# Edge loop of the GNN kernel: layout of the window sums in PSUM, and pacing of the row gathers between Pool and TensorE

A Trainium2 kernel in raw Bass, reviewed for correctness before it was run.

## The reference

~~~python
import numpy as np
import jax
import jax.numpy as jnp
def _softmax(x, axis=-1):
    return jax.nn.softmax(x, axis=axis)
def _gelu(x):
    return jax.nn.gelu(x, approximate=True)
def _silu(x):
    return jax.nn.silu(x)
def _sigmoid(x):
    return jax.nn.sigmoid(x)
def _layernorm(x, axis=-1, eps=1e-05):
    m = jnp.mean(x, axis=axis, keepdims=True)
    v = jnp.var(x, axis=axis, keepdims=True)
    return (x - m) / jnp.sqrt(v + eps)
def _scatter_add(tgt, idx, src, axis=0):
    return tgt.at[idx].add(src)
def _segment_sum(src, seg, n):
    return jax.ops.segment_sum(src, seg, n)
kernel_name = 'mk_gnn_resnorm_d1_gnn_r8_602edb'
def setup_inputs(seed: int=0):
    np.random.seed(seed)
    _w = jnp.asarray
    def _rec_inputs():
        import jax
        import jax.numpy as jnp
        _gk = jax.random.key(seed)
        x = -0.0003713 + 1 * jax.random.normal(jax.random.fold_in(_gk, 1), (6250, 128), jnp.float32)
        _s = jax.random.randint(jax.random.fold_in(_gk, 2), (50000,), 0, 6250, jnp.int32)
        _d = jax.random.randint(jax.random.fold_in(_gk, 3), (50000,), 0, 6250, jnp.int32)
        _loop = jnp.arange(6250, dtype=jnp.int32)
        src = jnp.concatenate([_s, _d, _loop])
        dst = jnp.concatenate([_d, _s, _loop])
        _o = jnp.argsort(dst, stable=True)
        src = src[_o]
        dst = dst[_o]
        edge_attr_64 = 0.000102155 + 1.00015 * jax.random.normal(jax.random.fold_in(_gk, 11), (106250, 64), jnp.float32)
        edge_weight = jax.random.uniform(jax.random.fold_in(_gk, 13), (106250,), jnp.float32, 0.0, 0.999999)
        return (x, src, dst, edge_attr_64, edge_weight)
    x, src, dst, edge_attr_64, edge_weight = _rec_inputs()
    def _L0_gnn_setup():
        import jax, jax.numpy as jnp
        import numpy as np
        N_NODES = 12500
        N_EDGES = 62500
        IN_CH = 128
        EDGE_CH = 64
        def _glorot(key, shape):
            fan_in, fan_out = (shape[0], shape[1])
            lim = (6.0 / (fan_in + fan_out)) ** 0.5
            return jax.random.uniform(key, shape, jnp.float32, -lim, lim)
        key = jax.random.key(seed)
        ks = jax.random.split(key, 14)
        x = jax.random.normal(ks[0], (N_NODES, IN_CH), jnp.float32)
        edge_index = jax.random.randint(ks[1], (2, N_EDGES), 0, N_NODES, jnp.int64)
        edge_attr = jax.random.normal(ks[2], (N_EDGES, EDGE_CH), jnp.float32)
        timestamps = jax.random.uniform(ks[3], (N_EDGES,), jnp.float32)
        We1 = _glorot(ks[4], (EDGE_CH, 2 * EDGE_CH))
        be1 = jnp.zeros((2 * EDGE_CH,), jnp.float32)
        We2 = _glorot(ks[5], (2 * EDGE_CH, IN_CH))
        be2 = jnp.zeros((IN_CH,), jnp.float32)
        Wt = _glorot(ks[6], (1, IN_CH))
        bt = jnp.zeros((IN_CH,), jnp.float32)
        Wn1 = _glorot(ks[7], (2 * IN_CH, IN_CH))
        bn1 = jnp.zeros((IN_CH,), jnp.float32)
        Wn2 = _glorot(ks[8], (IN_CH, IN_CH))
        bn2 = jnp.zeros((IN_CH,), jnp.float32)
        return {'x': x, 'edge_index': edge_index, 'edge_attr': edge_attr, 'timestamps': timestamps, 'We1': We1, 'be1': be1, 'We2': We2, 'be2': be2, 'Wt': Wt, 'bt': bt, 'Wn1': Wn1, 'bn1': bn1, 'Wn2': Wn2, 'bn2': bn2}
    _L0_gnn_all = _L0_gnn_setup()
    _L0_gnn_in = {k: v for k, v in _L0_gnn_all.items() if k in ('We1', 'be1', 'We2', 'be2', 'Wt', 'bt', 'Wn1', 'bn1', 'Wn2', 'bn2')}
    del _L0_gnn_all
    return {'x': x, 'src': src, 'dst': dst, 'edge_attr_64': edge_attr_64, 'edge_weight': edge_weight, 'L0_gnn_We1': _L0_gnn_in['We1'], 'L0_gnn_be1': _L0_gnn_in['be1'], 'L0_gnn_We2': _L0_gnn_in['We2'], 'L0_gnn_be2': _L0_gnn_in['be2'], 'L0_gnn_Wt': _L0_gnn_in['Wt'], 'L0_gnn_bt': _L0_gnn_in['bt'], 'L0_gnn_Wn1': _L0_gnn_in['Wn1'], 'L0_gnn_bn1': _L0_gnn_in['bn1'], 'L0_gnn_Wn2': _L0_gnn_in['Wn2'], 'L0_gnn_bn2': _L0_gnn_in['bn2']}
def reference(x, src, dst, edge_attr_64, edge_weight, L0_gnn_We1, L0_gnn_be1, L0_gnn_We2, L0_gnn_be2, L0_gnn_Wt, L0_gnn_bt, L0_gnn_Wn1, L0_gnn_bn1, L0_gnn_Wn2, L0_gnn_bn2):
    import jax
    import jax.numpy as jnp
    def _L0_gnn_ref(x, edge_index, edge_attr, timestamps, We1, be1, We2, be2, Wt, bt, Wn1, bn1, Wn2, bn2):
        import jax, jax.numpy as jnp
        import numpy as np
        N_NODES = 12500
        N_EDGES = 62500
        IN_CH = 128
        EDGE_CH = 64
        def _glorot(key, shape):
            fan_in, fan_out = (shape[0], shape[1])
            lim = (6.0 / (fan_in + fan_out)) ** 0.5
            return jax.random.uniform(key, shape, jnp.float32, -lim, lim)
        ts = timestamps[:, None]
        ef = jax.nn.relu(edge_attr @ We1 + be1) @ We2 + be2
        tw = jax.nn.sigmoid(ts @ Wt + bt)
        ef = ef * tw
        row, col = (edge_index[0], edge_index[1])
        combined = jnp.concatenate([x[row], ef], axis=1)
        msg = jax.nn.relu(combined @ Wn1 + bn1) @ Wn2 + bn2
        out = jax.ops.segment_sum(msg, col, num_segments=x.shape[0])
        return out + x
    edge_index = jnp.stack([src, dst])
    x = _layernorm(x + _L0_gnn_ref(x, edge_index, edge_attr_64, edge_weight, L0_gnn_We1, L0_gnn_be1, L0_gnn_We2, L0_gnn_be2, L0_gnn_Wt, L0_gnn_bt, L0_gnn_Wn1, L0_gnn_bn1, L0_gnn_Wn2, L0_gnn_bn2), axis=-1)
    return x
_drawn_inputs = setup_inputs
def setup_inputs(seed=0):
    import zlib
    import numpy as np
    out = dict(_drawn_inputs(seed))
    spreads = {'L0_gnn_be1': (0.0, 0.1),
     'L0_gnn_be2': (0.0, 0.1),
     'L0_gnn_bt': (0.0, 0.678),
     'L0_gnn_bn1': (0.0, 0.1),
     'L0_gnn_bn2': (0.0, 0.1)}
    factors = {'edge_weight': 8.0, 'L0_gnn_Wt': 7.903}
    for name, (base, spread) in spreads.items():
        noise = np.random.default_rng([zlib.crc32(name.encode()), seed]).standard_normal(out[name].shape)
        drawn = base * np.exp(spread * noise) if base else spread * noise
        out[name] = jnp.asarray(drawn.astype(out[name].dtype))
    for name, factor in factors.items():
        out[name] = (out[name] * factor).astype(out[name].dtype)
    return out
~~~

## The kernel before

This version passed the check below.

Parts that the change does not touch are left out, as marked.

~~~python
from contextlib import ExitStack
import concourse.bass as bass
from concourse import mybir
ALU = mybir.AluOpType
ACT = mybir.ActivationFunctionType
AX_X = mybir.AxisListType.X
F32 = mybir.dt.float32
BF16 = mybir.dt.bfloat16
I32 = mybir.dt.int32
DVE_ENGINE = mybir.EngineType.DVE
PE_ENGINE = mybir.EngineType.PE
ACT_ENGINE = mybir.EngineType.Activation
P = 128
TILES = 4
GE = TILES * P
SG = 4
SE = SG * GE
W = 64
EPS = 1e-5
NEWTON = 3
NEWTON_START = 0x5f375a86
RSTD_STEPS = 3 + 3 * NEWTON
BT = 4
XCH = 2
RING = 4
PAIR = 2
PE2 = PAIR * GE
EF_LAG, MSG_LAG, H_LAG, SUM_LAG, ADD_LAG, SUPER_LAG = 1, 2, 3, 3, 4, 6
RAW, RAW_BEFORE = 8, 4
ORDER = [0, 2, 1, 3]
SRC_AT = 7
def gnn_kernel(nc, x, src, dst, edge_attr, edge_weight, We1, be1, We2, be2, Wt, bt, Wn1, bn1, Wn2, bn2, out):
    N, C = x.shape
    E, F = edge_attr.shape
    SUPERS = 1 + E // SE
    G = SUPERS * SG
    SHARED = SUPERS * SE - E
    PAIRS = G // PAIR
    BODY = 4
    SLOTS = PAIR * BODY
    TURNS = SUPERS // 2
    SPAN_TABLES = 4
    SUFFIX_STEPS = next(n for n in range(16) if 1 << n >= SUPERS)
    STEPS = PAIRS + SUPER_LAG - 1
    ROWS = [P, G - P]
    BN = BT * P
    FULL = N // BN
    LAST = N - FULL * BN
    BLOCKS = [(P, BT)] * FULL + [(LAST, 1)]
    CHUNKS = FULL // XCH
    JOBS = BLOCKS + [(P, BT)] * RAW_BEFORE
    ZERO = -(-(N + W) // len(BLOCKS))
    assert C == P and F == 64 and E % SE and SUPERS % 2 == 0 and P < G <= 2 * P
    assert FULL % XCH == 0 and 0 < LAST <= P and 0 < SHARED <= GE
    assert TILES * C == BT * C and BT * C == BN and RAW == 2 * SG == SLOTS and RAW_BEFORE == SG
    table = nc.dram_tensor("node_table", (N, C), F32).ap()
    spans_dram = nc.dram_tensor("spans_dram", (G, 2), I32).ap()
    with ExitStack() as ctx:
        def sb(name, shape, dt=F32):
            return ctx.enter_context(nc.sbuf_tensor(name, shape, dt))
        def psum(name, shape):
            return ctx.enter_context(nc.psum_tensor(name, shape, F32))
        def sem(name):
            return ctx.enter_context(nc.semaphore(name))
# ... lines 65 to 74 left out
        staged_own = sb("staged_own", [P, 3, BT * C])
        raw_own = sb("raw_own", [P, RAW - RAW_BEFORE, GE])
        acc = sb("acc", [P, 2, N + W])
        sums, counts = acc[:, 0, :], acc[:, 1, :]
# ... lines 79 to 83 left out
        src_e = sb("src_e", [P, G, TILES], I32)
        raw_e = sb("raw_e", [P, RAW, TILES], I32)
        dst_e = sb("dst_e", [P, G, TILES])
        dst_more = sb("dst_more", [P, TILES])
# ... lines 88 to 95 left out
        eaT = sb("eaT", [P, 2, PAIR * 2 * P])
        h1 = sb("h1", [P, 2, PE2])
        tw = sb("tw", [P, 2, PE2])
        efw = sb("efw", [P, 2, PE2])
        gathered = sb("gathered", [P, SLOTS, GE])
        h = sb("h", [P, SLOTS, GE])
        onehot = sb("onehot", [P, 2, PAIR * TILES, W])
        onehot_more = sb("onehot_more", [P, TILES, W])
        found = sb("found", [P, BODY, PAIR, 2, W])
        hits_more = sb("hits_more", [P, W])
        ids_f = h[:, 0:4, :].rearrange("p (a b) e -> p a b e", a=2)
        table_sb = ([h1[:, b // 2, b % 2 * GE:(b % 2 + 1) * GE] for b in range(RING)] + [tw[:, 0, 0:GE]]
                    + [gathered[:, b, :] for b in range(SLOTS)])
        raw_rows = ([h[:, SLOTS - RAW_BEFORE + g, :] for g in range(RAW_BEFORE)]
                    + [raw_own[:, g, :] for g in range(RAW - RAW_BEFORE)])
        raw_pairs = [h[:, 4:6, :], h[:, 6:8, :], raw_own[:, 0:2, :], raw_own[:, 2:4, :]]
        xT = efw[:, :, :].rearrange("p a (b t n) -> p (a b) t n", b=2, t=BT)
        staged_sums, staged_counts = staged_own[:, 0, :], staged_own[:, 1, :]
        y_rows = staged_own[:, 2, :].rearrange("p (t c) -> p t c", c=C)
        psH = psum("psH", [P, 2, GE])
        psT = psum("psT", [P, PAIR * 2 * P])
        psS = psum("psS", [P, 512])
        psE = psum("psE", [P, 2, GE])
        psM = psum("psM", [P, PAIR, GE])
        pair_sums = psS[:, 0:PAIR * W].rearrange("p (q w) -> p q w", q=PAIR)
        y_ps = psS[:, PAIR * W:PAIR * W + 2 * C]
        last_sums = [psS[:, 0:W], psT[:, 0:W]]
        xT_banks = [psT[:, :], psS[:, :]]
        table_banks = [psE[:, 0, :], psE[:, 1, :], psM[:, 0, :], psM[:, 1, :]]
        end_banks = [psM[:, 0, 0:C], psE[:, 1, 0:C], psH[:, 0, 0:C], psH[:, 1, 0:C]]
        ids_banks = [[psH[:, 0, :], psH[:, 1, :]], [psM[:, 0, :], psM[:, 1, :]]]
        raw_bank = psS[:, :]
        raw_xT = onehot[:, 1, :, :].rearrange("p t w -> p (t w)")
        wn1_in, weights_in, late_in, src_in, dst_in = (
            sem(n) for n in ("wn1_in", "weights_in", "late_in", "src_in", "dst_in"))
        x_in = [sem(f"x_in{i}") for i in range(CHUNKS + 1)]
        table_out = [sem(f"table_out{i}") for i in range(3)]
        span_out, spans_in = sem("span_out"), sem("spans_in")
        ea_in = [sem(f"ea_in{i}") for i in range(2)]
        ew_in = [sem(f"ew_in{i}") for i in range(2)]
        raw_e_in = [sem(f"raw_e_in{i}") for i in range(3)]
        raw_in = [sem(f"raw_in{i}") for i in range(RAW)]
        gather_in = [sem(f"gather_in{i}") for i in range(BODY)]
        last_gather_in = [sem(f"last_gather_in{i}") for i in range(1 + TILES)]
        y_out = sem("y_out")
        ident_ready, zero_ready, window_ids_ready, tables_zero = (
            sem(n) for n in ("ident_ready", "zero_ready", "window_ids_ready", "tables_zero"))
        xT_ps, xT_ready, table_ps, table_ready = (sem(n) for n in ("xT_ps", "xT_ready", "table_ps", "table_ready"))
        raw_xT_ps, raw_xT_ready, raw_ps, raw_ready = (
# ... lines 145 to 189 left out
        def wait(eng, semaphore, value):
            if not (isinstance(value, int) and value <= 0):
                eng.wait_ge(semaphore, value)
        def wait_table(eng):
            for r, n in enumerate((RING, RING, len(BLOCKS) - 2 * RING)):
                eng.wait_ge(table_out[r], 16 * n)
        def live(i, k, lag):
            return not isinstance(i, int) or 0 <= i * BODY + k - lag < PAIRS
        def upto(n):
            return min(n, PAIRS) if isinstance(n, int) else n
        def super_at(i, k):
            return i * 2 + (k - SUPER_LAG) // 2
        def super_live(i, k):
            return k % 2 == 0 and (not isinstance(i, int) or 0 <= super_at(i, k) < SUPERS)
        def super_place(k):
            return (k - SUPER_LAG) * PAIR % SLOTS
        checked = {}
        def straight_line(eng, step, finish):
            for s in range(STEPS):
                if s == BODY:
                    eng.wait_ge(spans_ready, SPAN_TABLES)
                    eng.nop(nofuse=True)
                step(s // BODY, s % BODY)
                finish(s // BODY, s % BODY)
        def main_loop(eng, engine, step, finish, end, held):
# ... lines 215 to 218 left out
            eng.wait_ge(spans_ready, SPAN_TABLES)
            eng.nop(nofuse=True)
            most = nc.values_load(widest_all[0:1, 0:1], engines=(engine,), min_val=0, max_val=N - 1)
            with eng.If(most < W):
                for s in range(BODY, STEPS):
                    step(s // BODY, s % BODY)
                    finish(s // BODY, s % BODY)
                eng.nop(nofuse=True)
                end()
            with eng.Else():
# ... lines 229 to 240 left out
                for s in range(PAIRS, STEPS):
                    step(s // BODY, s % BODY)
                    finish(s // BODY, s % BODY)
                eng.nop(nofuse=True)
                end()
        STAGE, TILE, Y, SCALE, ROWS_AT = 0, 1, 3, 0, 1
# ... lines 247 to 279 left out
        N_WEIGHTS = len(loads_act) + len(loads_sp)
# ... lines 281 to 334 left out
            sp.wait_ge(last.y_done, 1)
            sp.dma_start(out_last, x_sb[0:LAST, FULL, 0:C]).then_inc(y_out, 16)
        @block.gpsimd
        def _(pool):
            pool.memset(ident[:, :], 0.0).then_inc(ident_ready, 1)
            pool.wait_ge(ident_ready, 1)
            pool.affine_select(out=ident[:, :], in_=ident[:, :], compare_op=ALU.not_equal, fill=1.0,
                               base=0, pattern=[[-1, P]], channel_multiplier=1).then_inc(ident_ready, 1)
            pool.iota(window_ids[:, :], pattern=[[1, W]], base=0, channel_multiplier=0,
                      allow_small_or_imprecise_dtypes=True).then_inc(window_ids_ready, 1)
            pool.memset(zero_c[:, :], 0.0).then_inc(zero_ready, 1)
            def gather_rows(to, rows, index, landed):
                pool.indirect_dma_start(to, None, rows, bass.IndirectOffsetOnAxis(index, 0)).then_inc(landed, 16)
            for g in range(RAW):
                if g % 2 == 0 and g <= SG:
                    pool.wait_ge(raw_e_in[g // 2], 16)
                for t in range(TILES):
                    gather_rows(raw_rows[g][:, t * C:(t + 1) * C], x, raw_e[:, g, ORDER[t]:ORDER[t] + 1], raw_in[g])
            pool.wait_ge(src_e_ready, 2)
            wait_table(pool)
            for p in range(RAW // PAIR, PAIRS):
                if p >= RAW // PAIR + BODY:
                    pool.wait_ge(pre_ready, p - (BODY - 1))
                    pool.nop(nofuse=True)
                if p > RAW // PAIR:
                    pool.wait_ge(gather_in[(p - 1) % BODY], (p - 1) // BODY * (16 * TILES * PAIR))
                    pool.nop(nofuse=True)
                for q in range(PAIR):
                    for t in range(TILES):
                        if p < PAIRS - 1:
                            landed = gather_in[p % BODY]
                        else:
                            landed = last_gather_in[0 if q == 0 else 1 + t]
                        gather_rows(gathered[:, p % BODY * PAIR + q, t * C:(t + 1) * C], table,
                                    src_e[:, p * PAIR + q, t:t + 1], landed)
        @block.scalar
        def _(act):
            for to, of in loads_first:
                act.dma_start(to, of).then_inc(wn1_in, 16)
            for to, of in loads_act:
                act.dma_start(to, of).then_inc(weights_in, 16)
            act.wait_ge(zero_ready, 1)
            nc.scalar.activation(shift[:, 0:1], zero_c[:, :], ACT.Sigmoid).then_inc(full.y_done, 1)
            def zero_counts(b):
                at = slice(b * ZERO, min(N + W, (b + 1) * ZERO))
                nc.scalar.activation(counts[:, at], zero_c[:, :].to_broadcast([P, at.stop - at.start]), ACT.Copy)\
                    .then_inc(tables_zero, 1)
            for b, (rows, n) in enumerate(JOBS):
                act.wait_ge(xT_ps, b + 1)
                wait(act, table_ps, b - (RING - 1))
                nc.scalar.activation(xT[:, b % RING, 0:n, 0:rows],
# ... lines 386 to 391 left out
            def copy_sums(g, k):
                act.wait_ge(sum_ps, g + 1)
                nc.scalar.activation(found[:, k % BODY, :, 0, :], pair_sums, ACT.Copy).then_inc(sums_ready, 1)
            def copy_last_sums(q):
                act.wait_ge(sum_ps, PAIRS + q)
# ... lines 397 to 413 left out
            def step(i, k):
# ... lines 415 to 430 left out
                if live(i, k, 0):
                    act.wait_ge(eaT_ps, s + 1)
                    nc.scalar.activation(eaT[:, k % 2, :], psT[:, :], ACT.Copy).then_inc(eaT_ready, 1)
                if s < RAW - RAW_BEFORE - 1:
                    copy_raw(s)
                if s == 0:
# ... lines 437 to 440 left out
                if live(i, k, 0):
# ... lines 442 to 446 left out
                    if s:
                        relu_h1(s)
                if s == RAW - RAW_BEFORE - 2:
                    copy_raw(s + 1)
            def weigh(s):
# ... lines 452 to 463 left out
            def copy_tiles(t):
                nc.scalar.activation(y_rows[:, t:t + 2, :].rearrange("p t c -> p (t c)"), y_ps, ACT.Copy)\
                    .then_inc(y_copied, 1)
            def make_rows(room, b, tiles):
                act.wait_ge(room.shift_ready, b + 1)
                act.nop(nofuse=True)
                for t in tiles:
                    nc.scalar.activation(room.x_at(b, t, 1).rearrange("p a c -> p (a c)"), room.y[:, t, :],
                                         ACT.Identity, bias=shift[:, t:t + 1], scale=rstd[:, t:t + 1])\
# ... lines 473 to 492 left out
            act.wait_ge(y_out, 16 * (FULL + 1))
        @block.tensor
        def _(pe):
            def transpose_ids(a, b):
                rows = ids_f[0:ROWS[b], a, b, :].rearrange("g (p j) -> g j p", j=TILES)
                for q, j in enumerate(ORDER):
                    mm = nc.tensor.transpose(ids_banks[a][b][:, q * P:q * P + ROWS[b]], rows[:, j, :],
                                             ident[0:ROWS[b], 0:ROWS[b]])
                mm.then_inc((src_ps, dst_ps)[a], 1)
            def transpose_x(b):
                rows, n = JOBS[b]
# ... lines 504 to 509 left out
                for q in range(n):
                    mm = nc.tensor.transpose(xT_banks[b % 2][:, q * P:q * P + rows],
                                             of[:, q * C:(q + 1) * C], ident[0:rows, 0:rows])
                mm.then_inc(xT_ps, 1)
            def multiply_x(b):
                rows, n = JOBS[b]
                pe.wait_ge(xT_ready, b + 1)
                wait(pe, table_ready, b - 3)
                for q in range(n):
                    mm = nc.tensor.matmul(table_banks[b % 4][0:rows, q * P:(q + 1) * P], xT[:, b % RING, q, 0:rows],
                                          wn1[:, 0, :], start=True, stop=True)
                mm.then_inc(table_ps, 1)
            pe.wait_ge(ident_ready, 2)
            for b in range(2):
# ... lines 524 to 541 left out
            def more_windows(m, s, k, wide):
                with pe.If(wide >= W):
                    wait(pe, efw_ready, upto(s - EF_LAG))
                    if isinstance(m, int) and m == SUPERS - 1:
                        pe.wait_ge(last_h, 1 + TILES)
                    else:
                        pe.wait_ge(h_ready, s - (SUPER_LAG - 2))
                    for q in range(SG):
                        lo, hi = span_of(PE_ENGINE, m * SG + q)
                        with pe.If(hi - lo >= W):
                            with pe.Fori(lo + W, hi + 1, W):
                                pe.reg_add(windows, windows, 1)
                                n = pe.snap(windows, min_val=1)
                                pe.wait_ge(more_onehot, n)
                                for t in range(TILES):
                                    mm = nc.tensor.matmul(psE[:, 0, 0:W],
                                                          h[:, super_place(k) + q, t * C:(t + 1) * C],
                                                          onehot_more[:, t, :], start=(t == 0), stop=(t == TILES - 1))
                                mm.then_inc(more_sum, 1)
                                pe.wait_ge(more_added, n)
            def multiply_tile(rows, room, at, bank):
                nc.tensor.matmul(bank, room.sums[:, at], wn2[:, :], start=True, stop=False)
                return nc.tensor.matmul(bank, room.counts[:, at], bn2_all[:, :], start=False, stop=True)
            def node_tiles(b, t):
                if t == 0:
                    pe.wait_ge(staged, b * 2 + 2)
                    pe.nop(nofuse=True)
                for q in range(2):
                    mm = multiply_tile(P, full, slice((t + q) * P, (t + q + 1) * P), y_ps[:, q * C:(q + 1) * C])
                if t + 2 == BT:
                    mm.then_inc(full.y_ps, 1)
            def add_up(to, k, q, t):
                return nc.tensor.matmul(to, h[:, (k - SUM_LAG) % BODY * PAIR + q, t * C:(t + 1) * C],
                                        onehot[:, (k - SUM_LAG) % 2, q * TILES + t, :],
                                        start=(t == 0), stop=(t == TILES - 1))
            def step(i, k):
                s = i * BODY + k
                if checked[PE_ENGINE] and super_live(i, k):
                    more_windows(super_at(i, k), s, k, widest_of(PE_ENGINE, super_at(i, k)))
                raw = isinstance(i, int) and i == 0
                if k == TILE and not (isinstance(i, int) and not 1 <= i < TURNS):
                    low["now"] = lowest_of(PE_ENGINE, i)
                if raw and k == 3:
                    raw_product(3)
                    pe.wait_ge(late_in, 32)
                if live(i, k, 0):
                    wait(pe, eaT_ready, s)
                    if k % 2 == 0:
                        pe.wait_ge(ea_in[k // 2], i * 16 + 16)
                    for q in range(PAIR):
                        for a in range(2):
                            mm = nc.tensor.transpose(psT[:, (a * PAIR + q) * P:(a * PAIR + q + 1) * P],
                                                     ea[k // 2][:, k % 2 * PAIR + q, a * P:(a + 1) * P], ident[:, :])
                    mm.then_inc(eaT_ps, 1)
                if raw and k < 3:
                    raw_transposes(k)
                if raw and k == 0:
                    pe.wait_ge(dst_moved, 2)
                    pe.wait_ge(table_ready, len(JOBS) - 1)
                    for r in range(2):
                        transpose_ids(1, r)
                late_sums = isinstance(i, int) and s in (SUM_LAG, PAIRS + 1)
                if not late_sums:
                    sums_step(i, k, s)
                if live(i, k, MSG_LAG):
                    g = s - MSG_LAG
                    if isinstance(i, int) and g == PAIRS - 1:
                        pe.wait_ge(pre_ready, PAIRS - 1)
                    if raw and k == MSG_LAG:
                        pe.wait_ge(dst_e_ready, 2)
                    pe.wait_ge(efw_ready, g + 1)
                    for q in range(PAIR):
                        for t in range(TILES):
                            of = slice((t * PAIR + q) * P, (t * PAIR + q + 1) * P)
                            mm = nc.tensor.matmul(psM[:, q, t * P:(t + 1) * P], efw[:, (k - MSG_LAG) % 2, of],
                                                  wn1[:, 1, :], start=True, stop=True)
                    mm.then_inc(msg_ps, 1)
                if raw and k == SUM_LAG:
                    pe.wait_ge(raw_ready, RAW - RAW_BEFORE)
                if late_sums:
                    sums_step(i, k, s)
                if live(i, k, 0):
                    pe.wait_ge(eaT_ready, s + 1)
                    if raw and k == 0:
                        pe.wait_ge(src_e_ready, 2)
                    for a in range(2):
                        mm = nc.tensor.matmul(psH[:, a, :], we1[a * F:(a + 1) * F, :],
                                              eaT[a * F:(a + 1) * F, k % 2, :], start=True, stop=True)
                    mm.then_inc(h1_ps, 1)
                if raw and k in (0, 2):
                    raw_product(k)
                if live(i, k, EF_LAG):
                    if raw and k == EF_LAG:
                        pe.wait_ge(table_ready, len(JOBS))
                        pe.wait_ge(h1_ready, 1)
                    if isinstance(i, int) and s - EF_LAG == PAIRS - 1:
                        pe.wait_ge(h1_ready, PAIRS)
                    for r in range(2):
                        mm = nc.tensor.matmul(psE[:, r, :], we2[:, :], h1[:, (k - EF_LAG) % 2, r * GE:(r + 1) * GE],
                                              start=True, stop=True)
                    mm.then_inc(ef_ps, 1)
                if raw and k == 1:
                    raw_product(1)
                if raw and k == 2:
                    raw_transposes(3)
            def sums_step(i, k, s):
                if live(i, k, SUM_LAG) and not (isinstance(i, int) and s - SUM_LAG == PAIRS - 1):
                    pe.wait_ge(h_ready, s - SUM_LAG + 1)
                if TILE <= k < TILE + BT // 2 and not (isinstance(i, int) and not 1 <= i < TURNS):
                    finish_one(pe, blocks, low["now"], lambda b: node_tiles(b, (k - TILE) * 2), k > TILE)
                if live(i, k, SUM_LAG):
                    g = s - SUM_LAG
                    if isinstance(i, int) and g == PAIRS - 1:
                        sum_last(k)
                    else:
                        for q in range(PAIR):
                            for t in range(TILES):
                                mm = add_up(pair_sums[:, q, :], k, q, t)
                        mm.then_inc(sum_ps, 1)
            def sum_last(k):
                pe.wait_ge(sums_ready, PAIRS - 1)
                for q in range(PAIR):
                    for t in range(TILES):
                        pe.wait_ge(last_h, 1 if q == 0 else 2 + t)
                        mm = add_up(last_sums[q], k, q, t)
                    mm.then_inc(sum_ps, 1)
                    if q == 0 and not checked[PE_ENGINE]:
                        multiply_counts()
            def multiply_counts():
                pe.wait_ge(last_counted, 2 * PAIR)
                nc.tensor.matmul(last.bank[0:LAST, 0:C], counts[:, FULL * BN:N], bn2_all[:, :], start=True, stop=False)
                b = pe.snap(blocks, min_val=0, max_val=FULL)
                with pe.If(b < FULL):
                    b = pe.snap(blocks, min_val=0, max_val=FULL - 1)
                    pe.wait_ge(staged, b * 2 + 1)
                    pe.nop(nofuse=True)
                    for t in range(BT):
                        nc.tensor.matmul(end_banks[t], staged_counts[:, t * P:(t + 1) * P], bn2_all[:, :],
                                         start=True, stop=False)
            def raw_transposes(n):
                pe.wait_ge(raw_in[RAW_BEFORE + n], 16 * TILES)
                wait(pe, raw_ready, n)
                for q in range(TILES):
                    mm = nc.tensor.transpose(raw_bank[:, q * P:(q + 1) * P],
                                             raw_rows[RAW_BEFORE + n][:, q * C:(q + 1) * C], ident[:, :])
                mm.then_inc(raw_xT_ps, 1)
            def raw_product(n):
                pe.wait_ge(raw_xT_ready, n + 1)
                for q in range(TILES):
                    mm = nc.tensor.matmul(raw_bank[:, q * P:(q + 1) * P], raw_xT[:, q * P:(q + 1) * P],
                                          wn1[:, 0, :], start=True, stop=True)
                mm.then_inc(raw_ps, 1)
            def finish(i, k):
                pass
            def finish_all(b):
                pe.wait_ge(staged, b * 2 + 2)
                pe.nop(nofuse=True)
                for q in range(BT):
                    at = slice(q * P, (q + 1) * P)
                    mm = multiply_tile(P, full, at, full.bank[:, at])
                mm.then_inc(full.y_ps, 1)
            def end():
                if checked[PE_ENGINE]:
                    multiply_counts()
                pe.wait_ge(last_pre, 1 + TILES)
                pe.wait_ge(acc_added, G)
                nc.tensor.matmul(last.bank[0:LAST, 0:C], sums[:, FULL * BN:N], wn2[:, :], start=False, stop=True)\
                    .then_inc(last.y_ps, 1)
                b = pe.snap(blocks, min_val=0, max_val=FULL)
                with pe.If(b < FULL):
                    b = pe.snap(blocks, min_val=0, max_val=FULL - 1)
                    pe.wait_ge(staged, b * 2 + 2)
                    pe.nop(nofuse=True)
                    for t in range(BT):
                        nc.tensor.matmul(end_banks[t], staged_sums[:, t * P:(t + 1) * P], wn2[:, :],
                                         start=False, stop=True).then_inc(end_ps if t < BT - 1 else full.y_ps, 1)
                    with pe.If(b < FULL - 1):
# ... lines 719 to 723 left out
        def _(dve):
# ... lines 725 to 804 left out
            def find_hits(to, dst_at):
                tiles = to.shape[1]
                return nc.vector.tensor_tensor(
                    to, window_ids[:, :].rearrange("p (a w) -> p a w", a=1).to_broadcast([P, tiles, W]),
                    dst_at.rearrange("p (t a) -> p t a", a=1).to_broadcast([P, tiles, W]), ALU.is_equal)
            def add_tiles(to, hot):
                return nc.vector.tensor_reduce(to, hot.rearrange("p t w -> p w t"), AX_X, ALU.add)
            def add_at(to, lo, what):
                at = to[:, bass.ds(lo, W)]
# ... lines 814 to 817 left out
            def more_windows(m, s, wide):
                with dve.If(wide >= W):
                    dve.wait_ge(acc_added, upto(s - ADD_LAG) * PAIR)
                    if isinstance(s, int) and s > PAIRS + 1:
                        dve.wait_ge(last_counted, 2 * PAIR)
                    for q in range(SG):
                        lo, hi = span_of(DVE_ENGINE, m * SG + q)
                        with dve.If(hi - lo >= W):
# ... lines 826 to 828 left out
                            dve.wait_ge(more_first, dve.snap(wide_groups, min_val=1))
                            dve.nop(nofuse=True)
                            with dve.Fori(lo + W, hi + 1, W) as at:
                                dve.reg_add(windows, windows, 1)
# ... lines 833 to 846 left out
            def make_pre(to, of, rows):
                return nc.vector.tensor_tensor(to, of, rows, ALU.add)
            def hot(g, k, q):
                find_hits(onehot[:, (k - MSG_LAG) % 2, q * TILES:(q + 1) * TILES, :],
                          dst_e[:, bass.ds(g * PAIR + q, 1), :].rearrange("p a t -> p (a t)")).then_inc(onehot_ready, 1)
            def hits(g, k):
                dve.wait_ge(onehot_ready, (g + 1) * PAIR)
                nc.vector.tensor_reduce(
                    found[:, (k - MSG_LAG) % BODY, :, 1, :],
                    onehot[:, (k - MSG_LAG) % 2, :, :].rearrange("p (q t) w -> p q w t", q=PAIR), AX_X, ALU.add)\
                    .then_inc(hits_ready, 1)
            def second_layer(g, k):
# ... lines 859 to 863 left out
            def pre(g, i, k):
                place = (k - MSG_LAG) % BODY
                at = slice(place * PAIR, (place + 1) * PAIR)
                dve.wait_ge(msg_ps, g + 1)
                if isinstance(g, int) and g < RAW // PAIR:
                    rows = raw_pairs[g]
                    if g < RAW_BEFORE // PAIR:
# ... lines 871 to 873 left out
                else:
                    rows = gathered[:, at, :]
                    dve.wait_ge(gather_in[place], (i - 1 if k < MSG_LAG else i) * (16 * TILES * PAIR))
                make_pre(h[:, at, :], psM[:, :, :], rows).then_inc(pre_ready, 1)
            def step(i, k):
                s = i * BODY + k
                if isinstance(i, int) and s == RAW - RAW_BEFORE - 1:
                    add_raw_bias(s)
                if checked[DVE_ENGINE] and super_live(i, k):
                    more_windows(super_at(i, k), s, widest_of(DVE_ENGINE, super_at(i, k)))
                    if isinstance(i, int) and super_at(i, k) == SUPERS - 1:
                        stage_first_counts()
                if isinstance(i, int) and s > PAIRS:
                    last_step(s)
                    return
                if live(i, k, ADD_LAG):
# ... lines 890 to 893 left out
                    add_found(lows[0], (k - ADD_LAG) % BODY, 0).then_inc(acc_added, 1)
                if live(i, k, MSG_LAG):
                    g = s - MSG_LAG
                    if isinstance(g, int) and g == 0:
                        dve.wait_ge(dst_e_ready, 2)
                    hot(g, k, 0)
                if live(i, k, ADD_LAG):
                    g = s - ADD_LAG
                    dve.wait_ge(acc_added, g * PAIR + 1)
                    add_found(lows[1], (k - ADD_LAG) % BODY, 1).then_inc(acc_added, 1)
                if live(i, k, MSG_LAG):
                    hot(s - MSG_LAG, k, 1)
                    hits(s - MSG_LAG, k)
                if isinstance(i, int) and s == PAIRS:
                    dve.wait_ge(sum_ps, PAIRS - 2)
                    for q in range(PAIR):
                        hot(PAIRS - 1, k + 1, q)
                    hits(PAIRS - 1, k + 1)
                    second_layer(PAIRS - 1, k)
                    pre(PAIRS - 2, i, k)
                    return
                if isinstance(i, int) and s == 0:
                    for r in range(2):
                        dve.wait_ge(dst_ps, 1 + r)
                        spread(dst_e, 1, r, dst_e_ready)
                    add_raw_bias(0)
                if live(i, k, MSG_LAG):
                    pre(s - MSG_LAG, i, k)
                if isinstance(i, int) and s == 2:
                    add_raw_bias(2)
                if live(i, k, EF_LAG):
                    if isinstance(i, int) and s < ADD_LAG:
                        dve.wait_ge(tw_ready, s - EF_LAG + 1)
                    second_layer(s - EF_LAG, k)
                if isinstance(i, int) and s == 1:
                    add_raw_bias(1)
                    find_lowest()
# ... lines 931 to 986 left out
            def stage_first_counts():
                b = dve.snap(blocks, min_val=0, max_val=FULL)
                with dve.If(b < FULL):
                    dve.wait_ge(last_counted, 2 * PAIR)
                    dve.nop(nofuse=True)
                    stage_one(dve.snap(blocks, min_val=0, max_val=FULL - 1), staged_counts, counts)
            def make_y(room, b, n, product):
                nc.vector.scalar_tensor_tensor(room.y, room.x_at(b, 0, n), 2.0, product,
                                               ALU.mult, ALU.add).then_inc(room.y_ready, 1)
                dve.wait_ge(room.y_ready, b + 1)
                dve.nop(nofuse=True)
                for t in range(n):
                    nc.vector.bn_stats(room.stats[:, t, :], room.y[:, t, :]).then_inc(room.stats_ready, 1)
            def moments(room, b, n):
                dve.wait_ge(room.stats_ready, b * n + n)
                dve.nop(nofuse=True)
                for t in range(n):
                    nc.vector.bn_aggr(mean_var[0:room.rows, room.at, :][:, t, :], room.stats[:, t, :])\
# ... lines 1005 to 1037 left out
            def block_y(b):
                dve.wait_ge(y_copied, b * 2 + 2)
                dve.nop(nofuse=True)
                make_y(full, b, BT, y_rows)
            def block_scale(b):
# ... lines 1043 to 1045 left out
            def finish(i, k):
                if k == SCALE and not (isinstance(i, int) and not 2 <= i <= TURNS):
                    finish_one(dve, blocks, lowest_of(DVE_ENGINE, i - 1), block_scale, True)
                if k == STAGE and not (isinstance(i, int) and not 1 <= i < TURNS):
                    wait(dve, acc_added, i * SLOTS - SLOTS)
                    low["now"] = lowest_of(DVE_ENGINE, i)
                    finish_one(dve, blocks, low["now"], stage, False)
                if k == Y and not (isinstance(i, int) and not 1 <= i < TURNS):
                    finish_one(dve, blocks, low["now"], block_y, False)
            def y_of(b):
                dve.wait_ge(full.y_ps, b + 1)
                dve.nop(nofuse=True)
                make_y(full, b, BT, tiled(full.bank[:, :]))
            def end_tile(b, t):
# ... lines 1060 to 1070 left out
            def end():
                dve.wait_ge(acc_added, G)
                b = dve.snap(blocks, min_val=0, max_val=FULL)
                with dve.If(b < FULL):
# ... lines 1075 to 1077 left out
                    for t in range(BT + 1):
# ... lines 1079 to 1081 left out
                        elif t == BT - 1:
                            dve.wait_ge(full.y_ps, b + 1)
                            dve.nop(nofuse=True)
                            end_tile(b, t).then_inc(full.y_ready, 1)
                        if t == BT:
                            dve.wait_ge(full.y_ready, b + 1)
                            dve.nop(nofuse=True)
                        elif t:
                            dve.wait_ge(end_y, t)
# ... lines 1091 to 1110 left out
_INS = ['x', 'src', 'dst', 'edge_attr_64', 'edge_weight', 'L0_gnn_We1', 'L0_gnn_be1', 'L0_gnn_We2', 'L0_gnn_be2',
        'L0_gnn_Wt', 'L0_gnn_bt', 'L0_gnn_Wn1', 'L0_gnn_bn1', 'L0_gnn_Wn2', 'L0_gnn_bn2']
_OUT = ((6250, 128), 'float32')
def kernel(**inputs):
# ... lines 1115 to 1120 left out
    for name in _INS:
        a = _np.ascontiguousarray(inputs[name])
        arrays[f"in_{name}"] = a
        args.append(nc.dram_tensor(f"in_{name}", a.shape, _mybir.dt.from_np(a.dtype), kind="ExternalInput").ap())
    shape, dtype = _OUT
    args.append(nc.dram_tensor("out_y", shape, _mybir.dt.from_np(_np.dtype(dtype)), kind="ExternalOutput").ap())
# ... lines 1127 to 1130 left out
~~~

## The change

The segment-sum matmuls that use `add_up_both` now stream the one-hot windows of both groups of a pair, so each of them has 128 moving columns instead of 64. The two useful 64-column blocks are picked from the ends of the `psS` bank. Pool no longer waits for one pair's gathers to land before it issues the next pair's, so up to four pairs can be in flight. TensorE is paced instead: before the `h1` matmuls of a step it waits until six of the eight row gathers for the pair two steps back have landed.

~~~diff
--- before.py
+++ after.py
@@ -116,9 +116,10 @@
         psT = psum("psT", [P, PAIR * 2 * P])
         psS = psum("psS", [P, 512])
         psE = psum("psE", [P, 2, GE])
         psM = psum("psM", [P, PAIR, GE])
-        pair_sums = psS[:, 0:PAIR * W].rearrange("p (q w) -> p q w", q=PAIR)
+        sums_at = [psS[:, 0:PAIR * W], psS[:, 512 - PAIR * W:512]]
+        pair_sums = psS[:, :].rearrange("p (a w) -> p a w", w=W)[:, 0:512 // W:512 // W - 1, :]
         y_ps = psS[:, PAIR * W:PAIR * W + 2 * C]
         last_sums = [psS[:, 0:W], psT[:, 0:W]]
         xT_banks = [psT[:, :], psS[:, :]]
         table_banks = [psE[:, 0, :], psE[:, 1, :], psM[:, 0, :], psM[:, 1, :]]
@@ -355,11 +356,8 @@
             for p in range(RAW // PAIR, PAIRS):
                 if p >= RAW // PAIR + BODY:
                     pool.wait_ge(pre_ready, p - (BODY - 1))
                     pool.nop(nofuse=True)
-                if p > RAW // PAIR:
-                    pool.wait_ge(gather_in[(p - 1) % BODY], (p - 1) // BODY * (16 * TILES * PAIR))
-                    pool.nop(nofuse=True)
                 for q in range(PAIR):
                     for t in range(TILES):
                         if p < PAIRS - 1:
                             landed = gather_in[p % BODY]
@@ -573,8 +571,12 @@
             def add_up(to, k, q, t):
                 return nc.tensor.matmul(to, h[:, (k - SUM_LAG) % BODY * PAIR + q, t * C:(t + 1) * C],
                                         onehot[:, (k - SUM_LAG) % 2, q * TILES + t, :],
                                         start=(t == 0), stop=(t == TILES - 1))
+            def add_up_both(to, k, q, t):
+                hot = onehot[:, (k - SUM_LAG) % 2, :, :].rearrange("p (a t) w -> p t a w", a=PAIR)[:, t, :, :]
+                return nc.tensor.matmul(to, h[:, (k - SUM_LAG) % BODY * PAIR + q, t * C:(t + 1) * C], hot,
+                                        start=(t == 0), stop=(t == TILES - 1))
             def step(i, k):
                 s = i * BODY + k
                 if checked[PE_ENGINE] and super_live(i, k):
                     more_windows(super_at(i, k), s, k, widest_of(PE_ENGINE, super_at(i, k)))
@@ -620,8 +622,9 @@
                     pe.wait_ge(raw_ready, RAW - RAW_BEFORE)
                 if late_sums:
                     sums_step(i, k, s)
                 if live(i, k, 0):
+                    follow_gathers(s, 6)
                     pe.wait_ge(eaT_ready, s + 1)
                     if raw and k == 0:
                         pe.wait_ge(src_e_ready, 2)
                     for a in range(2):
@@ -655,9 +658,9 @@
                         sum_last(k)
                     else:
                         for q in range(PAIR):
                             for t in range(TILES):
-                                mm = add_up(pair_sums[:, q, :], k, q, t)
+                                mm = add_up_both(sums_at[q], k, q, t)
                         mm.then_inc(sum_ps, 1)
             def sum_last(k):
                 pe.wait_ge(sums_ready, PAIRS - 1)
                 for q in range(PAIR):
@@ -677,8 +680,12 @@
                     pe.nop(nofuse=True)
                     for t in range(BT):
                         nc.tensor.matmul(end_banks[t], staged_counts[:, t * P:(t + 1) * P], bn2_all[:, :],
                                          start=True, stop=False)
+            def follow_gathers(s, tiles):
+                p = s - MSG_LAG
+                if isinstance(p, int) and RAW // PAIR <= p < PAIRS - 1:
+                    pe.wait_ge(gather_in[p % BODY], (p // BODY - 1) * (16 * TILES * PAIR) + 16 * tiles)
             def raw_transposes(n):
                 pe.wait_ge(raw_in[RAW_BEFORE + n], 16 * TILES)
                 wait(pe, raw_ready, n)
                 for q in range(TILES):
~~~

## The check

The check is the build for the chip, then a run in the instruction-level simulator with its race detector on. The run must end, and the outputs must be finite and agree with the reference within bounds. The ways it can end:

A. it passes
B. a data race: two accesses to the same memory (SBUF, PSUM or DRAM) that nothing orders, a PSUM bank conflict among them
C. a semaphore race: a wait that different increments can meet, or an increment or clear that is not ordered with a wait and can change what the wait sees
D. deadlock or hang: instructions wait on each other for ever, whether the build finds the cycle, the simulator stops, or the run times out
E. NaN or inf turns up in an output or on the way
F. wrong values: finite, but they differ from the reference by more than the check allows
G. a read of memory that was never written or still holds another tile's data, or an access out of bounds
H. the build refuses the kernel: no space, an operand or instruction that the hardware rules do not allow, or a check of the builder such as low-precision accumulation
I. the chip stops the program with an error

## The review, before the run

**Gather semaphores (least trust).** Each pair issues eight indirect DMAs on one semaphore, `landed = gather_in[p % BODY]`, and each adds 16. The DVE reader waits for the full count, `(16 * TILES * PAIR)` = 128 per turn, so all eight must have landed.

The new TensorE wait is different: `(p // BODY - 1) * (16 * TILES * PAIR) + 16 * tiles` with `tiles` = 6. For p = 4 it is 96 of 128, and for p = 8 it is 224 of 256. All eight DMAs are issued back to back with no wait between them, so nothing orders their completions.

The Trainium skill's DMA page says DMAs on one queue may finish out of order. It also says a partial count does not show which bytes landed. Any six of the eight, or partial increments from more of them, can therefore satisfy the wait.

TensorE reads no gathered rows behind this wait, so the numbers would survive. The wait itself is still ambiguous, which a semaphore race check looks for. The rest of the kernel avoids this form. The last pair, which needs per-tile arrival, has its own `last_gather_in[0 if q == 0 else 1 + t]`. `raw_in`, `x_in` and `table_out` are likewise split and waited on in full.

The wait is reached: s = 6 gives p = 4, an integer in the unrolled branch `most < W`. It would be harmless only if the checker treats Pool's queue as completing in order.

**The same wait against the next turn.** TensorE increments `msg_ps` for pair p before it reaches `follow_gathers`. DVE can then run `pre(p)`, and Pool can issue pair p+4 on the same semaphore before TensorE evaluates its wait. Those increments come only after all 128 of pair p, so a full-count wait would be unambiguous here.

**Removed Pool wait.** `gathered` slot reuse is still guarded by `pool.wait_ge(pre_ready, p - (BODY - 1))`: pair p overwrites pair p-4 only after its `pre`. Pairs 4 to 7 follow `wait_table(pool)`, which covers the `table_sb` aliases. At most 32 of these gathers are in flight, as many as the raw gathers already issued without landing waits. Safe.

**Deadlock.** Gather p needs `pre(p-4)`, whose message matmul is issued at step p-2. TensorE waits for gather p at step p+2. There is no cycle, and the count is reachable because only p = `PAIRS - 1` uses other semaphores.

**PSUM columns.** `sums_at` covers 0:128 and 384:512, and `y_ps` covers 128:384, so they are disjoint. In `sums_at[1]` the block of group 1 is 448:512. The `pair_sums` slice `0:8:7` selects blocks 0 and 7, which are columns 0:64 and 448:512. Correct.

**Written bits.** The q = 0 group finishes all four tiles before q = 1 starts, and the `y_ps` groups are also closed first. A later `start=True` clears bits, not data. Safe.

**`psS` reuse.** Raw products use the whole bank. Pair 0's sums come after `pe.wait_ge(raw_ready, RAW - RAW_BEFORE)`. The ACT copy still waits for `sum_ps`, incremented after both groups. `sum_last` waits for `sums_ready`.

**One-hot reads.** The q = 0 matmul now also reads q = 1's one-hots. `h_ready` follows `pre`, which follows `hits`, which waits `onehot_ready` for both. The release is `sum_ps` after both groups, as before. Off-diagonal blocks are finite and unread.

**Shapes.** `hot` is [P, 2, 64] with a 256-element step, into a [P, 128] output of equal count. A strict shape check or odd step-slice handling is a small build risk.

**Numerics.** The useful columns receive the same products in the same order.

Chances: A 27%, B 3%, C 59%, D 2%, E 1%, F 2%, G 1%, H 4%, I 1%.

Forecast: C.

## The result

The version failed with a semaphore race.

~~~text
SemaphoreRace: PE (I-7035) waits for semaphore $132 gather_in0 >= 96, which can be met by Pool (I-424) (incremented it to 16), Pool (I-427) (incremented it to 32), Pool (I-430) (incremented it to 48), Pool (I-433) (incremented it to 64), Pool (I-436) (incremented it to 80), Pool (I-439) (incremented it to 96) and also by Pool (I-430) (incremented it to 48), Pool (I-433) (incremented it to 64), Pool (I-436) (incremented it to 80), Pool (I-439) (incremented it to 96), Pool (I-442) (incremented it to 112), Pool (I-445) (incremented it to 128): on hardware the wait may pass after either.
~~~

## The repair

A later version passed the same check. Against the failing version:

~~~diff
--- before.py
+++ after.py
@@ -23,18 +23,19 @@
 BT = 4
 XCH = 2
 RING = 4
 PAIR = 2
 PE2 = PAIR * GE
 EF_LAG, MSG_LAG, H_LAG, SUM_LAG, ADD_LAG, SUPER_LAG = 1, 2, 3, 3, 4, 6
 RAW, RAW_BEFORE = 8, 4
 ORDER = [0, 2, 1, 3]
 SRC_AT = 7
+PART = (6, PAIR * TILES - 6)
 def gnn_kernel(nc, x, src, dst, edge_attr, edge_weight, We1, be1, We2, be2, Wt, bt, Wn1, bn1, Wn2, bn2, out):
     N, C = x.shape
     E, F = edge_attr.shape
     SUPERS = 1 + E // SE
     G = SUPERS * SG
     SHARED = SUPERS * SE - E
     PAIRS = G // PAIR
     BODY = 4
     SLOTS = PAIR * BODY
@@ -130,19 +131,19 @@
         wn1_in, weights_in, late_in, src_in, dst_in = (
             sem(n) for n in ("wn1_in", "weights_in", "late_in", "src_in", "dst_in"))
         x_in = [sem(f"x_in{i}") for i in range(CHUNKS + 1)]
         table_out = [sem(f"table_out{i}") for i in range(3)]
         span_out, spans_in = sem("span_out"), sem("spans_in")
         ea_in = [sem(f"ea_in{i}") for i in range(2)]
         ew_in = [sem(f"ew_in{i}") for i in range(2)]
         raw_e_in = [sem(f"raw_e_in{i}") for i in range(3)]
         raw_in = [sem(f"raw_in{i}") for i in range(RAW)]
-        gather_in = [sem(f"gather_in{i}") for i in range(BODY)]
+        gather_in = [[sem(f"gather_in{i}_{part}") for part in range(2)] for i in range(BODY)]
         last_gather_in = [sem(f"last_gather_in{i}") for i in range(1 + TILES)]
         y_out = sem("y_out")
         ident_ready, zero_ready, window_ids_ready, tables_zero = (
             sem(n) for n in ("ident_ready", "zero_ready", "window_ids_ready", "tables_zero"))
         xT_ps, xT_ready, table_ps, table_ready = (sem(n) for n in ("xT_ps", "xT_ready", "table_ps", "table_ready"))
         raw_xT_ps, raw_xT_ready, raw_ps, raw_ready = (
             sem(n) for n in ("raw_xT_ps", "raw_xT_ready", "raw_ps", "raw_ready"))
         src_cast, dst_cast, dst_moved = sem("src_cast"), sem("dst_cast"), sem("dst_moved")
         dst_shifted = sem("dst_shifted")
@@ -354,19 +355,19 @@
             pool.wait_ge(src_e_ready, 2)
             wait_table(pool)
             for p in range(RAW // PAIR, PAIRS):
                 if p >= RAW // PAIR + BODY:
                     pool.wait_ge(pre_ready, p - (BODY - 1))
                     pool.nop(nofuse=True)
                 for q in range(PAIR):
                     for t in range(TILES):
                         if p < PAIRS - 1:
-                            landed = gather_in[p % BODY]
+                            landed = gather_in[p % BODY][0 if q * TILES + t < PART[0] else 1]
                         else:
                             landed = last_gather_in[0 if q == 0 else 1 + t]
                         gather_rows(gathered[:, p % BODY * PAIR + q, t * C:(t + 1) * C], table,
                                     src_e[:, p * PAIR + q, t:t + 1], landed)
         @block.scalar
         def _(act):
             for to, of in loads_first:
                 act.dma_start(to, of).then_inc(wn1_in, 16)
             for to, of in loads_act:
@@ -617,19 +618,19 @@
                             of = slice((t * PAIR + q) * P, (t * PAIR + q + 1) * P)
                             mm = nc.tensor.matmul(psM[:, q, t * P:(t + 1) * P], efw[:, (k - MSG_LAG) % 2, of],
                                                   wn1[:, 1, :], start=True, stop=True)
                     mm.then_inc(msg_ps, 1)
                 if raw and k == SUM_LAG:
                     pe.wait_ge(raw_ready, RAW - RAW_BEFORE)
                 if late_sums:
                     sums_step(i, k, s)
                 if live(i, k, 0):
-                    follow_gathers(s, 6)
+                    follow_gathers(s, 0)
                     pe.wait_ge(eaT_ready, s + 1)
                     if raw and k == 0:
                         pe.wait_ge(src_e_ready, 2)
                     for a in range(2):
                         mm = nc.tensor.matmul(psH[:, a, :], we1[a * F:(a + 1) * F, :],
                                               eaT[a * F:(a + 1) * F, k % 2, :], start=True, stop=True)
                     mm.then_inc(h1_ps, 1)
                 if raw and k in (0, 2):
                     raw_product(k)
@@ -675,22 +676,22 @@
                 nc.tensor.matmul(last.bank[0:LAST, 0:C], counts[:, FULL * BN:N], bn2_all[:, :], start=True, stop=False)
                 b = pe.snap(blocks, min_val=0, max_val=FULL)
                 with pe.If(b < FULL):
                     b = pe.snap(blocks, min_val=0, max_val=FULL - 1)
                     pe.wait_ge(staged, b * 2 + 1)
                     pe.nop(nofuse=True)
                     for t in range(BT):
                         nc.tensor.matmul(end_banks[t], staged_counts[:, t * P:(t + 1) * P], bn2_all[:, :],
                                          start=True, stop=False)
-            def follow_gathers(s, tiles):
+            def follow_gathers(s, part):
                 p = s - MSG_LAG
                 if isinstance(p, int) and RAW // PAIR <= p < PAIRS - 1:
-                    pe.wait_ge(gather_in[p % BODY], (p // BODY - 1) * (16 * TILES * PAIR) + 16 * tiles)
+                    pe.wait_ge(gather_in[p % BODY][part], p // BODY * (16 * PART[part]))
             def raw_transposes(n):
                 pe.wait_ge(raw_in[RAW_BEFORE + n], 16 * TILES)
                 wait(pe, raw_ready, n)
                 for q in range(TILES):
                     mm = nc.tensor.transpose(raw_bank[:, q * P:(q + 1) * P],
                                              raw_rows[RAW_BEFORE + n][:, q * C:(q + 1) * C], ident[:, :])
                 mm.then_inc(raw_xT_ps, 1)
             def raw_product(n):
                 pe.wait_ge(raw_xT_ready, n + 1)
@@ -874,19 +875,20 @@
                 dve.wait_ge(msg_ps, g + 1)
                 if isinstance(g, int) and g < RAW // PAIR:
                     rows = raw_pairs[g]
                     if g < RAW_BEFORE // PAIR:
                         dve.wait_ge(table_ready, len(BLOCKS) + (g + 1) * PAIR)
                     else:
                         dve.wait_ge(raw_ready, (g + 1) * PAIR - RAW_BEFORE)
                 else:
                     rows = gathered[:, at, :]
-                    dve.wait_ge(gather_in[place], (i - 1 if k < MSG_LAG else i) * (16 * TILES * PAIR))
+                    for part in range(2):
+                        dve.wait_ge(gather_in[place][part], (i - 1 if k < MSG_LAG else i) * (16 * PART[part]))
                 make_pre(h[:, at, :], psM[:, :, :], rows).then_inc(pre_ready, 1)
             def step(i, k):
                 s = i * BODY + k
                 if isinstance(i, int) and s == RAW - RAW_BEFORE - 1:
                     add_raw_bias(s)
                 if checked[DVE_ENGINE] and super_live(i, k):
                     more_windows(super_at(i, k), s, widest_of(DVE_ENGINE, super_at(i, k)))
                     if isinstance(i, int) and super_at(i, k) == SUPERS - 1:
                         stage_first_counts()
~~~

## Which parts matter

Each of these was run through the same check:

- only the part of the repair at lines 32 to 32 (from `def gnn_kernel(nc, x, src, dst, edge_attr, edge_weight, We1, be1, We2,`) of the failing version: failed with a semaphore race, as before
- only the part of the repair at lines 626 to 626 (from `follow_gathers(s, 6)`) of the failing version: passed the check

## Why

The fault is the wait that the change adds on TensorE: `pe.wait_ge(gather_in[p % BODY], (p // BODY - 1) * (16 * TILES * PAIR) + 16 * tiles)`, called as `follow_gathers(s, 6)`.

Pool issues eight gathers per pair, all on one semaphore, `landed = gather_in[p % BODY]`, and each adds 16. No wait stands between the eight, so nothing orders their completions. A threshold of 96 out of 128 can be met by any six of them.

The message shows this. `gather_in0 >= 96` means `p % BODY` is 0 and `p // BODY - 1` is 0, so p = 4, and with `MSG_LAG` = 2 the step is s = 6. The tool names eight increments, 16 to 128, which are the eight gathers of that pair. It lists the first six (I-424 to I-439) as one way to pass the wait and the last six (I-430 to I-445) as another.

The other waits on this semaphore ask for full turns. DVE waits for `16 * TILES * PAIR` = 128 per turn. The Pool wait that the change deleted also asked for multiples of 128. A full count has only one set of increments that can meet it. The next turn's increments cannot mix in: from p = 8 on, Pool issues pair p only after `pool.wait_ge(pre_ready, p - (BODY - 1))`, which covers the `pre` of pair p-4, and that `pre` follows the full count of pair p-4.

The part runs decide which lines matter. The part at line 32 adds only the constant `PART`; nothing then uses it, and the race stays. The part at line 626 alone passes. It leaves the old body of `follow_gathers` in place, so its 0 is `tiles` = 0. The threshold becomes 0 for pairs 4 to 7 and 128 for pair 8, the whole of the turn before. The ambiguous wait is gone, but so is the pacing: a threshold of 0 never holds TensorE back, and the later thresholds ask only for gathers up to the pair four earlier.

The complete repair keeps the pacing and removes the ambiguity. The same 0 now selects part 0 of a pair's two semaphores. `PART` is 6 and 2. The first six gathers count on part 0, the last two on part 1, and TensorE waits for `p // BODY * (16 * PART[part])`, which for p = 4 is 96 out of 96. DVE now waits on both parts, so its guard still covers all eight gathers. The semaphore split, Pool's choice of part, the new body and the DVE loop belong together and serve this pacing. Within that design they cure the wait rather than hide it, since it now states that six named gathers have landed. Those hunks without the others are not run.

The `psS` layout, `add_up_both`, `pair_sums` and the removal of Pool's landing wait do not cause the failure by themselves. All of them are still in the version that passes with line 626 alone.

The evidence does not settle what the pacing is worth in time.

## On a chip

Probably no wrong result on a chip: TensorE reads no gathered rows behind this wait, DVE still waits for all 128 before `make_pre`, and the version whose wait is 0 for pairs 4 to 7 passed. The pacing would be loose, because the Trainium skill's page "DMA: Bandwidth & Descriptors" says a partial semaphore count does not tell which bytes have landed. This rests on that page, the code and the part run; no chip run is shown.

## The review in hindsight

The forecast was right in letter and in place. The deciding step was to compare the threshold with the turn's total, "For p = 4 it is 96 of 128", and to add that the eight DMAs are "issued back to back with no wait between them, so nothing orders their completions". The message reports that pair and that threshold.

The review was also right to clear the removed Pool wait and the new PSUM layout. Both remain in the version that passes with line 626 alone. It rightly separated harm to the numbers, which it ruled out, from ambiguity of the wait.

One claim went further than the printed code. It says that "`raw_in`, `x_in` and `table_out` are likewise split and waited on in full". The waits on `x_in` are not printed, and for `raw_in` only those in `raw_transposes` are. The forecast did not depend on it.

## What to carry to other kernels

When a change adds a wait on a semaphore that several DMAs increment, compare the threshold with the sum of all increments that may have been issued by then, those of earlier turns included. If the threshold is above 0 but smaller than that sum, and nothing orders those DMAs among themselves or against the wait, different subsets can meet it, and the check refuses the wait even where no data is read behind it. To wait for part of a batch, give that part its own semaphore, wait for its full count, make every consumer of the whole batch wait on all parts, and check that the next batch on that semaphore is issued only after this one has landed.
